# A change to a kernel

A Trainium2 kernel in raw Bass. Each change is traced through the code before it is run; then its result is given, and at the end why.

## The inputs

The reference program's inputs, by name, type and shape:

~~~text
x: float32 [4096, 128]
adj: float32 [4096, 4096]
L0_gnn_W_proj: float32 [128, 128]
L0_gnn_b_proj: float32 [128]
L0_gnn_W_gcn: float32 [128, 128]
L0_gnn_b_gcn: float32 [128]
L0_ffn_Wg: float32 [8, 128]
L0_ffn_bg: float32 [8]
L0_ffn_W1: float32 [8, 512, 128]
L0_ffn_b1: float32 [8, 512]
L0_ffn_W2: float32 [8, 128, 512]
L0_ffn_b2: float32 [8, 128]
~~~

## The kernel

This version passes the check below. Parts that the changes do not touch are left out, as marked.

~~~python
import numpy as np
import concourse.bass as bass
from concourse import mybir
from contextlib import ExitStack
P = 128
IW = 512
CK = 4
WS = 128.0
WX = 16.0
ROW = 130
TS = 256
def gnn_moe_layer(nc, x, adj_tiles, adj_rows, w_proj, b_proj, w_gcn, b_gcn,
                  w_gate, b_gate, w1, b1, w2, b2, out):
    fp32, bf16, fp16, i32 = mybir.dt.float32, mybir.dt.bfloat16, mybir.dt.float16, mybir.dt.int32
    ALU, ACT, AX = mybir.AluOpType, mybir.ActivationFunctionType, mybir.AxisListType
    N, D = x.shape
    C = N // P
    TOPK = 350
    EPS = 1e-5
    E, H = b2.shape[0], w1.shape[2]
    HB = H // P
    NB = N // IW
    NK = C // CK
    NBUF = 4
    R = 4
    SEG = P // R
    STEPS = 15
    SUB = IW // P
    PIECES = [(0, CK), (CK, 3 * CK), (3 * CK, C)]
    XG = 4
    Q = 2 * SUB
    RS = N + TS
    NF = 2 * N // TS
    NT = (2 * N // P + E) // 2
    NHALF = 2 * (NT - NF)
    NX = 8
# ... lines 37 to 45 left out
    ORDER = list(range(1, NB // 2 + 1)) + [0] + list(range(NB // 2 + 1, NB))
# ... lines 47 to 50 left out
    FIX = NK + OUT + 2
    STEP0 = FIX + 7
    TIE = STEP0 + STEPS
# ... lines 54 to 58 left out
    xs = nc.dram_tensor("routed_rows", (E * RS + TS, ROW), fp32).ap()
    ys = nc.dram_tensor("expert_rows", (2 * N, D), fp32).ap()
    ctx = ExitStack()
    with ctx:
        ctx.enter_context(nc.allow_low_precision(reason="counts of at most 128 are exact"))
        def sb(name, shape, dt=fp32):
            return ctx.enter_context(nc.sbuf_tensor(name, shape, dt))
        def sem(name):
            return ctx.enter_context(nc.semaphore(name))
# ... lines 68 to 75 left out
        marks = sb("marks", [P, 2, CK, IW], bf16)
        aug = sb("aug", [P, 2, 2, SUB, ROW])
# ... lines 78 to 84 left out
        ysb = a_flat[:, 2560:2560 + NX * TS].rearrange("p (n s d) -> p n s d", n=NX, s=2)
# ... lines 86 to 89 left out
        xmeta = sb("xmeta", [P, NT, 2, 2])
# ... lines 91 to 97 left out
        ones_bf = sb("ones_bf", [P, P], bf16)
        before = sb("before", [P, P], bf16)
        same_row = sb("same_row", [P, P], bf16)
        before_row = sb("before_row", [P, P], bf16)
        ones_h = sb("ones_h", [P, P], fp16)
# ... lines 103 to 138 left out
        rowval = sb("rowval", [P, P])
        rowsc = sb("rowsc", [P, P])
        rowbf = sb("rowbf", [P, 4, P], bf16)
# ... lines 142 to 146 left out
        cand = sb("cand", [P, 4], i32)
        ncand = sb("ncand", [P, 4], bf16)
# ... lines 149 to 158 left out
        eidx_i = sb("eidx_i", [P, SUB, E], i32)
# ... lines 160 to 162 left out
        ex = sb("ex", [P, SUB])
        p1 = sb("p1", [P, SUB])
        dest = sb("dest", [P, 2, C], i32)
        place = sb("place", [P, Q, E])
        slots = sb("slots", [P, 2, Q], i32)
        base = sb("base", [P, E])
        base_i = sb("base_i", [P, E], i32)
        pad = sb("pad", [P, 2, ROW])
        tnum_i = sb("tnum_i", [1, NTA, E], i32)
# ... lines 172 to 176 left out
        tiles_i = sb("tiles_i", [1, E], i32)
# ... lines 178 to 181 left out
        whole_i = sb("whole_i", [1, E], i32)
        first_e = sb("first_e", [1, N1], i32)
        first_r = sb("first_r", [1, N1], i32)
        tile_e = sb("tile_e", [1, NTA])
        tile_ei = sb("tile_ei", [1, NTA], i32)
        half_e = sb("half_e", [1, NHALF], i32)
        half_r = sb("half_r", [1, NHALF], i32)
# ... lines 189 to 193 left out
        tile_ri = sb("tile_ri", [1, NTA], i32)
        pad_i = sb("pad_i", [1, E], i32)
        bank = [ctx.enter_context(nc.psum_tensor(f"bank{i}", [P, 512], fp32)) for i in range(8)]
        ps_feat, ps_cnt = bank[0:2], bank[2:4]
        ps_x2, ps_xn = bank[4], bank[5]
# ... lines 199 to 204 left out
        in_stream, in_tiles = Space(ps_x2, ps_xn, bank[6]), Space(bank[5], bank[7], bank[7])
        def space(i):
            return in_tiles if i == NB - 1 else in_stream
        ps_ncand = bank[7][:, 0:4]
        ps_tie = bank[7][:, 8:10]
        ps_flag = bank[6][:, 200:202]
# ... lines 211 to 217 stand in the diff
            return bank[q + 2 * half]
        s_x = [sem(f"s_xpiece{i}") for i in range(len(PIECES))]
        s_w = sem("s_w")
        s_small = sem("s_small")
# ... lines 222 to 237 left out
        s_h2 = sem("s_h2")
        s_gp = sem("s_gp")
        s_g = sem("s_g")
        s_a = [sem(f"s_a{i}") for i in range(NBUF)]
# ... lines 242 to 248 stand in the diff
        s_cnt = sem("s_cnt")
        s_redo = sem("s_redo")
        s_flagged = sem("s_flagged")
        s_nflags = sem("s_nflags")
# ... lines 253 to 261 left out
        class RoundSems:
            def __init__(self, v):
# ... lines 264 to 268 left out
                self.part = sem("s_part" + v)
# ... lines 270 to 275 left out
                self.ft = sem("s_ft" + v)
                self.fix = sem("s_fix" + v)
        class RouteSems:
            def __init__(self, v):
# ... lines 280 to 285 stand in the diff
                self.cut = sem("s_cut" + v)
                self.ax = sem("s_ax" + v)
                self.r3 = sem("s_r3" + v)
                self.score = sem("s_score" + v)
                self.df = sem("s_df" + v)
                self.ex = sem("s_ex" + v)
                self.oh = sem("s_oh" + v)
                self.meta = sem("s_meta" + v)
                self.r4 = sem("s_r4" + v)
                self.sl = sem("s_sl" + v)
                self.scat = [sem(f"s_scat{i}" + v) for i in range(2)]
        early, general = RoundSems("_early"), RoundSems("_general")
        routed, rerouted = RouteSems(""), RouteSems("_again")
# ... lines 299 to 309 left out
        s_y = sem("s_y")
        s_yo = sem("s_yo")
        s_sc = [sem(f"s_sc{i}") for i in range(NX)]
        s_yl = [sem(f"s_yl{i}") for i in range(NK)]
        s_sum = sem("s_sum")
        s_out = sem("s_out")
        def fetch_rows(eng, f, r):
            eng.wait_ge(f.ids, r + 1)
            eng.sem_inc(s_spare, 1)
            for q in range(R):
                row = eng.value_load(ids[0:1, q:q + 1], min_val=0, max_val=N - 1)
                eng.dma_start(rowval[q * SEG:(q + 1) * SEG, :], adj_rows[bass.ds(row, 1), :]
                              .rearrange("o (s f) -> s (o f)", s=SEG)).then_inc(f.rows, 16)
        def loads_of(t):
            return sum(4 if v % NT >= NF else 2 for v in range(t % NX, t + 1, NX))
        def load_experts(nc, eng, table_e, t, n):
            return nc.values_load_multi_w_load_instructions(
                table_e[0:1, bass.ds(t, n)], engines=[eng.engine], min_val=0, max_val=E - 1,
# ... lines 328 to 332 left out
        def read_rounds(eng):
            eng.wait_ge(s_nr, 1)
            eng.sem_inc(s_spare, 1)
            return eng.value_load(nrounds[0:1, 0:1], min_val=1, max_val=N // R)
        def norm_scale(eng, link, c0, n):
# ... lines 338 to 347 left out
            for step in range(3):
                link(eng.tensor_tensor(tp, rs, rs, ALU.mult))
                link(eng.tensor_tensor(tp, tp, vr, ALU.mult))
                last = eng.scalar_tensor_tensor(rs, tp, 1.5, rs, ALU.add, ALU.mult)
# ... lines 352 to 356 left out
        def _(sp):
# ... lines 358 to 363 left out
            for n in range(NCH):
                if n >= NBUF:
                    sp.wait_ge(s_sq, n - NBUF + 1)
                    sp.wait_ge(s_raw, n - NBUF + 1)
                sp.dma_start(abuf[:, n % NBUF, :, :], adj_tiles[n // NK, n % NK, :, :, :]).then_inc(s_a[n % NBUF], 16)
# ... lines 369 to 387 left out
            def next_halves(run):
# ... lines 389 to 391 left out
                for j in range(NHALF):
# ... lines 393 to 398 left out
                    sp.dma_start(xmeta[:, t % NT, s, :], xs[bass.ds(row, P), D:ROW]).then_inc(s_xl[u], 16)
# ... lines 400 to 406 left out
            def last_loads(run, rs):
                sp.wait_ge(s_pads, 16 * ((run + 1) * E + 1))
                for i in range(2):
                    sp.wait_ge(rs.scat[i], NB // 2 * Q * 16)
# ... lines 411 to 423 left out
            sp.wait_ge(s_raw, NCH - NBUF + 1)
            for i in range(2):
                sp.wait_ge(routed.scat[i], SIX // 2 * Q * 16)
# ... lines 427 to 434 left out
            with sp.If(redo > 0):
# ... lines 436 to 443 left out
                for i in range(2):
                    sp.wait_ge(rerouted.scat[i], NB // 2 * Q * 16)
# ... lines 446 to 458 left out
            sp.wait_ge(s_out, NK * 16)
        @block.gpsimd
        def _(pool):
            links = [0]
            def link(ins):
                links[0] += 1
                ins.then_inc(s_pool, 1)
                pool.wait_ge(s_pool, links[0])
# ... lines 467 to 471 left out
            pool.dma_start(gate_b[:, :], b_gate.rearrange("(o e) -> o e", o=1).to_broadcast([P, E])).then_inc(s_small, 16)
# ... lines 473 to 480 left out
            pool.wait_ge(s_xn1, NK)
# ... lines 482 to 496 left out
            link(pool.affine_select(out=same_row[:, :].rearrange("p (r s) -> p r s", r=R),
                                    in_=ones_bf[:, :].rearrange("p (r s) -> p r s", r=R),
                                    compare_op=ALU.is_ge, fill=0.0, base=0, pattern=grid, channel_multiplier=1))
            link(pool.affine_select(out=same_row[:, :].rearrange("p (r s) -> p r s", r=R),
                                    in_=same_row[:, :].rearrange("p (r s) -> p r s", r=R),
                                    compare_op=ALU.is_ge, fill=0.0, base=SEG - 1, pattern=[[SEG, R], [0, SEG]],
# ... lines 503 to 505 left out
            pool.iota(dest[:, :, :].rearrange("p k (g c) -> p k g c", c=CK), [[CK, 2], [2 * IW, NK], [1, CK]], base=0,
                      channel_multiplier=2 * CK)
# ... lines 508 to 511 left out
            for b in range(STEPS):
                for k in range(4):
                    pool.memset(bits[:, b, k:k + 1], k << (2 * (STEPS - 1 - b)))
# ... lines 515 to 518 left out
            link(pool.memset(ncand[:, :], float(P)))
            pool.memset(pad[:, :, D:D + 1].bitcast(i32), NOWHERE).then_inc(s_padb, 1)
# ... lines 521 to 530 left out
            link(pool.tensor_scalar(b2_f[:, :, :], b2_f[:, :, :], WS, 0.0, ALU.mult, ALU.add))
# ... lines 532 to 541 left out
            def unit_column():
                pool.wait_ge(s_gp, NK)
                row = aug[:, :, :, :, 0:D].bitcast(fp16)
                pool.memset(row[:, :, :, :, 2 * D - 1:2 * D], 0.0)
                pool.memset(row[:, :, :, :, D - 1:D], 1.0).then_inc(s_one, 1)
            def bias_row():
                pool.wait_ge(s_b1, 2)
                pool.wait_ge(s_split, 2 * NPC)
                for v, dst in enumerate((w1h, w1l)):
# ... lines 551 to 564 stand in the diff
            bias_row()
            for i, b in enumerate(ORDER):
# ... lines 567 to 574 stand in the diff
            for t in range(NT):
                store_tile(t, t % NX)
                if t == LAST_SCATTER:
                    scatter(NB - 1, routed)
            redo = read_redo(pool)
            with pool.If(redo > 0):
                for u in range(NX):
                    pool.wait_ge(s_sc[u], ((NT - 1 - u) // NX + 1) * 32)
                for i in range(NB):
                    scatter(i, rerouted)
                for t in range(NT, 2 * NT):
                    store_tile(t, t % NX)
        @block.vector
        def _(dve):
            chain = [s_dve, 0]
            def link(ins):
                chain[1] += 1
                ins.then_inc(chain[0], 1)
                dve.wait_ge(chain[0], chain[1])
            def normal_group(g):
                if g >= XG:
                    dve.wait_ge(s_tr, g - XG + 1)
                for c in range(g * CK, (g + 1) * CK):
                    ins = dve.tensor_scalar(xnorm[g % XG][:, c % CK, :], xres[:, c, :], mean[:, c:c + 1],
                                            rstd[:, c:c + 1], ALU.subtract, ALU.mult)
                ins.then_inc(s_xn1, 1)
            for i, (c0, c1) in enumerate(PIECES):
                dve.wait_ge(s_x[i], 16)
                for c in range(c0, c1):
                    last = dve.bn_stats(stats[:, c, :], xres[:, c, :])
                link(last)
# ... lines 606 to 612 stand in the diff
                links[0] += 1
                ins.then_inc(f.chain, 1)
                dve.wait_ge(f.chain, r * CHAIN + links[0])
            def pick_rows(f, r, row):
                links[0] = 0
                rlink(f, r, dve.max(top[:, :], row))
                dve.tensor_scalar(ids[:, :], top[:, :], -1.0, 0.0, ALU.add, ALU.max).then_inc(f.ids, 1)
                dve.scalar_tensor_tensor(row, row, top[:, R - 1:R], row, ALU.is_lt, ALU.mult)
                rlink(f, r, dve.memset(thr[:, :], 0.0))
            def square_rows(f, r):
                dve.wait_ge(f.rows, (r + 1) * 16 * R)
                dve.scalar_tensor_tensor(rowval[:, :], rowval[:, :], 0.0, rowval[:, :], ALU.max, ALU.mult
                                         ).then_inc(f.rsq, 1)
            def count_candidates(f, r, b):
                rlink(f, r, dve.tensor_tensor(cand[:, :], bits[:, b, :], thr[:, :].bitcast(i32).to_broadcast([P, 4]),
# ... lines 628 to 637 stand in the diff
                                                     ALU.is_ge, ALU.mult))
                rlink(f, r, dve.tensor_reduce(thr[:, :], okc[:, :], AX.X, ALU.max))
            def count_ties(f, r):
                dve.tensor_scalar(rowgt[:, :], rowval[:, :], thr[:, 0:1], None, ALU.is_gt, ALU.add,
                                  accum_out=pair[:, 0:1])
                dve.tensor_scalar(roweq[:, :], rowval[:, :], thr[:, 0:1], None, ALU.is_equal, ALU.add,
                                  accum_out=pair[:, 1:2]).then_inc(f.part, 1)
                dve.wait_ge(f.part, (r + 1) * TOTS)
                rlink(f, r, dve.tensor_tensor_scan(rowsc[:, :], ones_f[:, :], roweq[:, :], 0.0, ALU.mult, ALU.add))
            def mask_rows(f, r):
                dve.wait_ge(f.tot, (r + 1) * TOTS)
                rlink(f, r, dve.tensor_scalar(need[:, :], ps_tie[:, 0:1], -1.0, float(TOPK), ALU.mult, ALU.add))
                rlink(f, r, dve.tensor_tensor(need[:, :], need[:, :], ps_tie[:, 1:2], ALU.subtract))
                rlink(f, r, dve.scalar_tensor_tensor(roweq[:, :], rowsc[:, :], need[:, 0:1], roweq[:, :],
                                                     ALU.is_le, ALU.mult))
                rlink(f, r, dve.tensor_tensor(rowgt[:, :], rowgt[:, :], roweq[:, :], ALU.add))
                dve.tensor_tensor(rowgt[:, :], rowgt[:, :], rowval[:, :], ALU.mult).then_inc(f.keep, 1)
# ... lines 655 to 657 left out
            def write_features(f, r):
                dve.wait_ge(f.fix, r + 1)
                dve.sem_inc(s_spare, 1)
                rows = [dve.value_load(ids[0:1, q:q + 1], min_val=0, max_val=N - 1) for q in range(R)]
                for q in range(R):
                    rlink(f, r, dve.tensor_copy(feat_t[:, bass.ds(rows[q], 1)], fixed[:, q:q + 1]))
                assert links[0] == CHAIN, links
            def spread(v):
                return v[:, :].rearrange("p (c o) -> p c o", o=1).to_broadcast([P, SUB, E])
            def first_of_max(src, m, onehot):
                link(dve.tensor_reduce(m[:, :], src, AX.X, ALU.max))
                link(dve.tensor_tensor(hit[:, :, :], src, spread(m), ALU.is_equal))
                link(dve.tensor_tensor(hit[:, :, :], hit[:, :, :], eidx[:, :, :], ALU.mult))
                link(dve.tensor_reduce(pick[:, :], hit[:, :, :], AX.X, ALU.max))
                return dve.tensor_tensor(onehot, eidx[:, :, :], spread(pick), ALU.is_equal)
            def add_features(i, b, rs):
# ... lines 674 to 679 left out
                for cc in range(SUB):
                    last = dve.bn_stats(stats[:, b * SUB + cc, :], xres[:, b * SUB + cc, :])
                link(last)
                norm_scale(dve, link, b * SUB, SUB).then_inc(rs.ns, 1)
            def normalise(i, b, rs):
                dve.wait_ge(rs.ns, i + 1)
                if i:
                    dve.wait_ge(rs.r2, i)
                    dve.wait_ge(rs.cut, 2 * i)
                for cc in range(SUB):
                    c = b * SUB + cc
                    last = dve.tensor_scalar(nrm[:, cc, :], xres[:, c, :], mean[:, c:c + 1],
                                             rstd[:, c:c + 1], ALU.subtract, ALU.mult)
                last.then_inc(rs.xn, 1)
            def cut_rows(i, rs):
                q = i % 2
                if i >= 2:
                    dve.wait_ge(rs.scat[q], i // 2 * Q * 16)
# ... lines 698 to 700 left out
                row = aug[:, q, 0, :, 0:D].bitcast(fp16)
                dve.tensor_copy(row[:, :, 0:D - 1], nrm[:, :, 0:D - 1]).then_inc(rs.cut, 1)
                dve.wait_ge(rs.cut, 2 * i + 1)
                dve.tensor_tensor(row[:, :, D:2 * D - 1], nrm[:, :, 0:D - 1], row[:, :, 0:D - 1], ALU.subtract
                                  ).then_inc(rs.cut, 1)
            def choose(i, b, rs):
                dve.wait_ge(rs.r3, i + 1)
                dve.tensor_tensor(scores[:, :, :], space(i).gate.rearrange("p (c e) -> p c e", e=E),
                                  gate_b[:, :].rearrange("p (o e) -> p o e", o=1).to_broadcast([P, SUB, E]), ALU.add
# ... lines 710 to 712 left out
                    dve.wait_ge(rs.r4, i)
                link(first_of_max(scores[:, :, :], m1, oh[:, 0:SUB, :]))
                link(dve.scalar_tensor_tensor(masked[:, :, :], oh[:, 0:SUB, :], -3.0e38, scores[:, :, :],
                                              ALU.mult, ALU.add))
# ... lines 717 to 732 stand in the diff
                link(dve.tensor_tensor(place[:, :, :], space(i).place,
                                       base[:, :].rearrange("p (o e) -> p o e", o=1).to_broadcast([P, Q, E]), ALU.add))
                link(dve.tensor_tensor(place[:, :, :], place[:, :, :], oh[:, :, :], ALU.mult))
                if i >= 2:
                    dve.wait_ge(rs.scat[q], i // 2 * Q * 16)
                dve.tensor_reduce(slots[:, q, :], place[:, :, :], AX.X, ALU.add)
                dve.tensor_tensor(base[:, :], base[:, :], space(i).total, ALU.add).then_inc(rs.sl, 1)
                dve.wait_ge(rs.sl, i + 1)
            def counts_out(ib):
                dve.wait_ge(s_pc, ib + 1)
                dve.tensor_copy(count[:, ib * SUB:(ib + 1) * SUB], counts_of(ib)).then_inc(s_cnt, 1)
            def mark_positive(n):
                ib, k = n // NK, n % NK
                mark, bits_in = marks[:, ib % 2, :, :], abuf[:, n % NBUF, :, :].bitcast(i32)
                dve.wait_ge(s_a[n % NBUF], (n // NBUF + 1) * 16)
                if k == 0:
                    if ib >= 2:
                        dve.wait_ge(s_pc, ib - 1)
                    dve.tensor_scalar(mark, bits_in, 1.0, None, ALU.min).then_inc(s_raw, 1)
# ... lines 752 to 762 stand in the diff
                    hi, lo = w2h[:, j, :, :].rearrange("p b d -> p (b d)"), w2l[:, j, :, :].rearrange("p b d -> p (b d)")
                    src = wstage[:, i % 4, :]
                    dve.wait_ge(s_wst[i % 4], (i // 4 + 1) * 16)
                    dve.tensor_scalar(hi, src, WS, None, ALU.mult).then_inc(s_whi, 1)
                    dve.wait_ge(s_whi, i + 1)
                    dve.scalar_tensor_tensor(lo, src, WS, hi, ALU.mult, ALU.subtract).then_inc(s_split, 1)
                else:
                    dve.wait_ge(s_fold, j + 1)
                    dve.tensor_copy(w1h[:, j, :], bank[4 + j % 2][:, :]).then_inc(s_whi, 1)
                    dve.wait_ge(s_whi, i + 1)
                    dve.tensor_tensor(w1l[:, j, :], bank[4 + j % 2][:, :], w1h[:, j, :], ALU.subtract
                                      ).then_inc(s_split, 1)
            def split_bias():
                dve.wait_ge(s_b1t, 1)
                link(dve.tensor_scalar(b1_f[:, :], bank[7][0:E * HB, 0:P], WX, None, ALU.mult))
# ... lines 778 to 780 left out
            def flag_rows():
# ... lines 782 to 784 left out
                dve.tensor_reduce(flagged[:, 0:1], flags[:, :], AX.X, ALU.add)
                dve.tensor_reduce(flagged[:, 1:2], flags[:, 0:SUB], AX.X, ALU.add).then_inc(s_flagged, 1)
            def decide_redo():
                dve.wait_ge(s_nflags, 1)
                link(dve.tensor_copy(nflags[:, :], ps_flag[0:1, :]))
                link(dve.tensor_scalar(nflags[:, 1:2], nflags[:, 1:2], float(R), None, ALU.min))
                dve.tensor_tensor(redo_i[:, :], nflags[:, 0:1], nflags[:, 1:2], ALU.subtract).then_inc(s_redo, 1)
            def find_tiles(expert, row, t0, rows, first):
# ... lines 793 to 795 left out
                link(dve.tensor_tensor(past[:, run, :], at,
                                       ends[:, :].rearrange("p (o e) -> p o e", o=1).to_broadcast(tt), ALU.is_ge))
                link(dve.tensor_reduce(tile_e[:, run], past[:, run, :], AX.X, ALU.add))
                link(dve.tensor_tensor(jump[:, run, :], past[:, run, :],
                                       skip[:, :].rearrange("p (o e) -> p o e", o=1).to_broadcast(tt), ALU.mult))
                link(dve.tensor_reduce(tile_r[:, run], jump[:, run, :], AX.X, ALU.add))
# ... lines 802 to 820 left out
            def last_tiles():
# ... lines 822 to 833 left out
                find_tiles(tile_ei[:, N1:NF], tile_ri[:, N1:NF], N1, TS, used_0).then_inc(s_tab, 1)
            def last_halves():
                link(dve.tensor_tensor(placed[:, 0:E], tiles[:, :], ends[:, :], ALU.subtract))
                link(dve.tensor_scalar(placed[:, 0:E], placed[:, 0:E], float(NF), 0.0, ALU.add, ALU.max))
# ... lines 838 to 842 left out
                link(dve.tensor_scalar(skip[:, :], halves[:, :], -float(P), float(RS), ALU.mult, ALU.add))
                link(dve.scalar_tensor_tensor(skip[:, :], placed[:, 1:E + 1], float(P), skip[:, :], ALU.mult, ALU.add))
                link(dve.tensor_tensor(halves[:, :], halves[:, :], placed[:, 0:E], ALU.subtract))
# ... lines 846 to 851 stand in the diff
                    if n == START[i] + AT_SECOND:
                        choose_second(i, b, routed)
            def route_steps(n):
                for i, b in enumerate(ORDER):
                    if n == START[i] + AT_ADD:
                        add_features(i, b, routed)
                    if n == START[i] + AT_NORM:
                        cut_rows(i, routed)
# ... lines 860 to 866 stand in the diff
                ready_steps(n)
                if n < NCH:
                    mark_positive(n)
# ... lines 870 to 872 left out
                if n == NK + 2:
                    split_bias()
                if NK <= n < NCH and n % NK == OUT + 1:
                    counts_out(n // NK - 1)
# ... lines 877 to 881 left out
                    dve.tensor_tensor(key0[:, :], key0[:, :], rowidf[:, 0:SUB], ALU.mult).then_inc(s_key0, 1)
                if n == FIX + 2:
                    dve.wait_ge(s_keyrow0, 16)
# ... lines 885 to 896 stand in the diff
                    rows_turned(early, 0)
                if n == TIE + 7:
                    write_features(early, 0)
# ... lines 900 to 910 left out
            for t in range(NT):
# ... lines 912 to 920 left out
                    last_tiles()
                if FFN + t == END + 1:
                    last_halves()
# ... lines 924 to 930 stand in the diff
                dve.tensor_tensor(key[:, :], flags[:, :], rowidf[:, :], ALU.mult).then_inc(s_key, 1)
                dve.wait_ge(s_keyrow, 16)
                link(dve.tensor_scalar(keyflag, keyrow, 0.0, None, ALU.is_gt))
                link(dve.tensor_reduce(nflag[:, :], keyflag, AX.X, ALU.add))
                link(dve.tensor_scalar(nflag[:, :], nflag[:, :], 1.0 / R, 0.5 - 0.5 / R, ALU.mult, ALU.add))
                dve.tensor_scalar(nrounds[:, :], nflag[:, :], 1.0, None, ALU.max).then_inc(s_nr, 1)
                rounds = read_rounds(dve)
                with dve.Fori(0, rounds) as r:
                    pick_rows(general, r, keyrow)
                    square_rows(general, r)
                    for b in range(STEPS):
                        count_candidates(general, r, b)
                        raise_threshold(general, r, b)
                    count_ties(general, r)
# ... lines 945 to 950 left out
                for i, b in enumerate(ORDER):
                    add_features(i, b, rerouted)
                    normalise(i, b, rerouted)
# ... lines 954 to 960 stand in the diff
                last_tiles()
                last_halves()
                for t in range(NT, 2 * NT):
                    cut_h(t, t % 2)
                chain[:] = before_if
            for g in range(NK):
                xb = xres[:, g * CK:(g + 1) * CK, :]
# ... lines 968 to 971 left out
        def _(act):
# ... lines 973 to 977 left out
            act.activation(ex[:, 0:1], ident[:, 0:1], ACT.Tanh)
# ... lines 979 to 986 left out
            def turned_out(g):
                act.wait_ge(s_tr, g + 1)
                act.activation(xnorm_t[:, g * IW:(g + 1) * IW], [ps_x2, ps_xn][g % 2][:, :], ACT.Copy
                               ).then_inc(s_trc, 1)
            def projected_out(g):
# ... lines 992 to 994 left out
                act.activation(h2t[:, g % 2, :], bank[6 + g % 2][:, :], ACT.Tanh, bias=bp_sb[:, 0:1]).then_inc(s_h2, 1)
            def gcn_out(g):
                act.wait_ge(s_gp, g + 1)
                act.activation(g_sb[:, g * CK:(g + 1) * CK, :],
                               ps_feat[1][:, :].rearrange("p (c d) -> p c d", c=CK), ACT.Copy).then_inc(s_g, 1)
# ... lines 1000 to 1006 left out
            def tanh_rows(f, r):
                act.wait_ge(f.rsq, r + 1)
                act.activation(rowval[:, :], rowval[:, :], ACT.Tanh).then_inc(f.val, 1)
            def features_out(f, r):
                act.wait_ge(f.fmm, r + 1)
                act.activation(fixrow[0:R, :], ps_fixrow, ACT.Copy).then_inc(f.frow, 1)
            def relu_rows(f, r):
                act.wait_ge(f.ft, r + 1)
                act.activation(fixed[:, :], ps_fixt[:, 0:R], ACT.Relu, bias=bg_sb[:, 0:1]).then_inc(f.fix, 1)
            def copy_norm(i, rs):
# ... lines 1017 to 1020 left out
                act.activation(xnt[:, :], space(i).xn[:, :], ACT.Copy).then_inc(rs.xt, 1)
                act.wait_ge(rs.cut, 2 * i + 2)
                act.activation(aug[:, q, 1, :, 0:D], aug[:, q, 0, :, 0:D], ACT.Copy).then_inc(rs.ax, 1)
            def exp_diff(i, rs):
                act.wait_ge(rs.df, i + 1)
                act.activation(ex[:, :], ex[:, :], ACT.Exp).then_inc(rs.ex, 1)
            def feat_out(ib):
                act.wait_ge(s_pe, (ib + 1) * NK)
                act.activation(feat_t[:, ib * IW:(ib + 1) * IW], ps_feat[ib % 2][:, :], ACT.Relu,
                               bias=bg_sb[:, 0:1]).then_inc(s_ev, 1)
            def route_steps(n):
                for i in range(NB):
                    if n == START[i] + AT_COPY:
                        copy_norm(i, routed)
                    if n == START[i] + AT_EXP:
                        exp_diff(i, routed)
            for n in range(FFN):
# ... lines 1038 to 1043 left out
                if n + 1 < NK:
                    gcn_out(n + 1)
                if n + 2 < NK:
                    projected_out(n + 2)
                if n + 3 < NK:
                    turned_out(n + 3)
                if n >= NK and n % NK == (OUT if n < NCH else 0):
                    if n // NK <= NB:
                        feat_out(n // NK - 1)
# ... lines 1053 to 1056 left out
                if n == FIX + 3:
                    fetch_rows(act, early, 0)
                if n == FIX + 6:
                    tanh_rows(early, 0)
                if n == TIE + 4:
                    features_out(early, 0)
                if n == TIE + 6:
                    relu_rows(early, 0)
# ... lines 1065 to 1071 stand in the diff
                                   ps_h(q, half)[:, :], ACT.Relu).then_inc(s_relu, 1)
# ... lines 1073 to 1083 stand in the diff
                    y_out(t - 1, (t - 1) % NX)
                route_steps(FFN + t)
            y_out(NT - 1, (NT - 1) % NX)
            redo = read_redo(act)
            with act.If(redo > 0):
# ... lines 1089 to 1093 left out
                for i in range(NB):
                    copy_norm(i, rerouted)
                    exp_diff(i, rerouted)
                for t in range(NT, 2 * NT):
                    relu_h(t, t % 2)
                    if t > NT:
                        y_out(t - 1, (t - 1) % NX)
                y_out(2 * NT - 1, (2 * NT - 1) % NX)
            for g in range(NK):
                act.wait_ge(s_sum, g + 1)
                act.dma_start(out[g * IW:(g + 1) * IW, :].rearrange("(c p) d -> p c d", p=P),
                              xres[:, g * CK:(g + 1) * CK, :]).then_inc(s_out, 16)
        @block.tensor
        def _(pe):
            def transposes(src, dst, done):
                for cc in range(CK):
                    last = pe.transpose(dst[:, cc * P:(cc + 1) * P], src(cc), ident[:, :])
                last.then_inc(done, 1)
            pe.wait_ge(s_ident, 1)
            def turn_group(g):
# ... lines 1114 to 1116 left out
                transposes(lambda cc: xnorm[g % XG][:, cc, :], [ps_x2, ps_xn][g % 2], s_tr)
            def project(g):
# ... lines 1119 to 1121 left out
                pe.matmul(bank[6 + g % 2][:, :], wp_sb[:, :], xnorm_t[:, g * IW:(g + 1) * IW],
                          start=True, stop=True).then_inc(s_proj, 1)
            def gcn(g):
# ... lines 1125 to 1127 left out
                for cc in range(CK):
                    last = pe.matmul(ps_feat[1][:, cc * P:(cc + 1) * P], h2t[:, g % 2, cc * P:(cc + 1) * P],
                                     wg_sb[:, :], start=True, stop=True)
                last.then_inc(s_gp, 1)
# ... lines 1132 to 1137 left out
            def total_candidates(f, r, b):
                pe.wait_ge(f.part, r * TOTS + b + 1)
                pe.matmul(ps_ncand, same_row[:, :], ncand[:, :], start=True, stop=True).then_inc(f.tot, 1)
            def total_ties(f, r):
                pe.wait_ge(f.part, (r + 1) * TOTS)
# ... lines 1143 to 1148 left out
            def row_features(f, r, cs=range(C)):
                pe.wait_ge(f.rtc, r + 1)
                for c in cs:
                    last = pe.matmul(ps_fixrow, row_t[:, c::SEG], g_sb[:, c, :], start=(c == 0), stop=(c == C - 1))
                if cs[-1] == C - 1:
                    last.then_inc(f.fmm, 1)
# ... lines 1155 to 1157 left out
            def features_back(i, b, rs):
                if i:
                    pe.wait_ge(rs.x2, i)
                transposes(lambda cc: feat_t[:, (b * SUB + cc) * P:(b * SUB + cc + 1) * P], space(i).x2, rs.r1)
            def normal_transpose(i, rs):
# ... lines 1163 to 1165 left out
                transposes(lambda cc: nrm[:, cc, :], space(i).xn, rs.r2)
            def gate(i, rs):
# ... lines 1168 to 1170 left out
                for cc in range(SUB):
                    dst = space(i).gate[:, cc * E:(cc + 1) * E]
                    last = pe.matmul(dst, xnt[:, cc * P:(cc + 1) * P], gate_w[:, :], start=True, stop=True)
                last.then_inc(rs.r3, 1)
            def places(i, rs):
# ... lines 1176 to 1178 left out
                for j in range(Q - 1):
                    n = Q - 1 - j
                    pe.matmul(ps_place[:, j + 1:, :], ones_bf[:, :],
                              oh[:, j:j + 1, :].to_broadcast([P, n, E]), start=False, stop=(j == Q - 2),
                              skip_group_check=True)
                for j in range(Q):
                    last = pe.matmul(ps_total, ones_bf[:, :], oh[:, j, :], start=(j == 0), stop=(j == Q - 1))
                last.then_inc(rs.r4, 1)
            def chunk_features(n):
                ib, k, buf = n // NK, n % NK, n % NBUF
                if k == 0 and ib >= 2:
                    pe.wait_ge(s_ev, ib - 1)
                if ib == 0:
                    pe.wait_ge(s_g, k + 1)
# ... lines 1193 to 1198 stand in the diff
            def block_counts(ib):
                if ib >= 2:
                    pe.wait_ge(s_cnt, ib - 1)
                if ib == 0:
# ... lines 1203 to 1212 stand in the diff
                pe.matmul(ps_flag, ones_bf[:, :], flagged[:, :], start=True, stop=True).then_inc(s_nflags, 1)
            def route_steps(n):
                for i, b in enumerate(ORDER):
                    if n == START[i]:
# ... lines 1217 to 1221 left out
                        features_back(i, b, routed)
                    if n == START[i] + AT_TURN:
                        normal_transpose(i, routed)
                    if n == START[i] + AT_GATE:
                        gate(i, routed)
                    if n == START[i] + AT_PLACE:
                        places(i, routed)
# ... lines 1229 to 1236 stand in the diff
                    turn_rows(early, 0)
                if n == TIE + 3:
                    row_features(early, 0, range(C // 2))
                if n == TIE + 4:
                    row_features(early, 0, range(C // 2, C))
                if n == TIE + 6:
                    turn_features(early, 0)
# ... lines 1244 to 1249 left out
                if n + 1 < NK:
                    gcn(n + 1)
                if n + 2 < NK:
                    project(n + 2)
                if n + 3 < NK:
                    turn_group(n + 3)
                if n == NK + 1:
                    pe.wait_ge(s_small, 80)
                    pe.transpose(bank[7][0:E * HB, 0:P], b1_sb[:, :], ident[:, :]).then_inc(s_b1t, 1)
                for j in range(NPC):
                    i = NPC + j
                    if n == WAT[i] - 1:
                        if j == 0:
                            pe.wait_ge(s_one, 1)
                            pe.wait_ge(s_trc, NK)
# ... lines 1265 to 1267 left out
                        pe.matmul(bank[4 + j % 2][:, :], fold[:, :], wstage[:, i % 4, :], start=True, stop=True
                                  ).then_inc(s_fold, 1)
            def layer1(t, q, es, fresh=False):
                u, n = t % NX, TS // len(es)
                pe.wait_ge(s_xl[u], loads_of(t) * 16)
                for hb in range(HB):
                    if not fresh and hb % 2 == 0:
                        pe.wait_ge(s_hs, (t - 2) * 2 + hb // 2 + 1)
                    for s, e in enumerate(es):
                        dst = ps_h(q, hb // 2)[:, hb % 2 * TS + s * n:hb % 2 * TS + (s + 1) * n]
                        hi = w1h[:, bass.ds(e, 1), hb * P:(hb + 1) * P].rearrange("p o h -> p (o h)")
                        lo = w1l[:, bass.ds(e, 1), hb * P:(hb + 1) * P].rearrange("p o h -> p (o h)")
                        rows = slice(s * n, (s + 1) * n)
                        pe.matmul(dst, hi, xhl[:, u, 0, rows], start=True, stop=False)
                        pe.matmul(dst, hi, xhl[:, u, 1, rows], start=False, stop=False)
                        last = pe.matmul(dst, lo, xhl[:, u, 0, rows], start=False, stop=True)
                    if hb % 2:
# ... lines 1285 to 1295 stand in the diff
                        if g == 0 and hb % 2 == 0:
                            pe.wait_ge(s_hs, t * 2 + hb // 2 + 1)
# ... lines 1298 to 1309 stand in the diff
                experts = {t: [e] for t, e in enumerate(load_experts(nc, pe, first_e, 0, NX))}
                layer1(run * NT, run * NT % 2, experts[0], fresh=not run)
                for t in range(NT):
                    beside(t)
                    now, after = run * NT + t, run * NT + t + 1
# ... lines 1315 to 1317 left out
                    if t + 1 == NF:
# ... lines 1319 to 1321 left out
                        for j in range(NHALF // 2):
                            experts[NF + j] = es[2 * j:2 * j + 2]
                    elif t + 1 < NF and (t + 1 == N1 or (t + 1) % NX == 0):
                        table_e, end = (first_e, N1) if t + 1 < N1 else (tile_ei, NF)
# ... lines 1326 to 1328 left out
                    if t + 1 < NT:
# ... lines 1330 to 1342 left out
            with pe.If(redo > 0):
                rounds = read_rounds(pe)
                with pe.Fori(0, rounds) as r:
                    for b in range(STEPS):
                        total_candidates(general, r, b)
# ... lines 1348 to 1352 left out
                for i, b in enumerate(ORDER):
                    features_back(i, b, rerouted)
                    normal_transpose(i, rerouted)
                    gate(i, rerouted)
                    places(i, rerouted)
                expert_tiles(1, lambda t: None)
def kernel(**inputs):
# ... lines 1360 to 1363 left out
    N = adj.shape[0]
    C = N // P
    w1, w2, b1 = a["L0_ffn_W1"], a["L0_ffn_W2"], a["L0_ffn_b1"]
    E, H, D = w1.shape
# ... lines 1368 to 1389 left out
~~~

## The check

Each version is built for the chip and then run in the instruction-level simulator with its race detector on. The run must end, and the outputs must be finite and agree with the reference within bounds. A version can fail by a data race, a semaphore race, a deadlock, NaN or inf, wrong values, a read of memory that it has not written, or a refusal by the build. The simulator fills memory that was never written with NaN and refuses most reads of bytes that still belong to an earlier tile.

## Change 1, to the kernel above

~~~diff
--- before.py
+++ after.py
@@ -211,7 +211,9 @@
         ps_rowt = bank[7][:, 128:256]
         ps_fixrow = bank[7][0:R, 256:256 + D]
         ps_fixt = bank[7][:, 384:384 + P]
-        ps_y = bank[4][:, 0:2 * D]
+        ps_y, ps_y2 = bank[4][:, 0:2 * D], bank[5][:, 0:D]
+        def y_half(t, s):
+            return ps_y2 if s and t % NT >= NF else ps_y[:, s * D:(s + 1) * D]
         def counts_of(ib):
             return bank[6][:, 192:192 + SUB] if ib == NB - 1 else ps_cnt[ib % 2][:, 0:SUB]
         def ps_h(q, half):
@@ -242,7 +244,6 @@
         s_sq = sem("s_sq")
         s_t = sem("s_t")
         s_raw = sem("s_raw")
-        s_ind = sem("s_ind")
         s_pe = sem("s_pe")
         s_pc = sem("s_pc")
         s_ev = sem("s_ev")
@@ -280,6 +281,7 @@
                 self.r1 = sem("s_r1" + v)
                 self.x2 = sem("s_x2" + v)
                 self.ns = sem("s_ns" + v)
+                self.to = sem("s_to" + v)
                 self.xn = sem("s_xn" + v)
                 self.r2 = sem("s_r2" + v)
                 self.xt = sem("s_xt" + v)
@@ -551,14 +553,20 @@
                     pool.dma_start(dst[P - 1:P, :, :].rearrange("o e (b p) -> o (e b) p", p=P),
                                    b1_h[:, v, :].rearrange("r (o p) -> r o p", o=1)).then_inc(s_b1row, 16)
             def scatter(i, rs):
+                q, b = i % 2, ORDER[i]
+                pool.wait_ge(rs.cut, 2 * i + 2)
+                for k in range(2):
+                    last = pool.tensor_copy(aug[:, q, k, :, D].bitcast(i32), dest[:, k, b * SUB:(b + 1) * SUB])
+                last.then_inc(rs.to, 1)
+                pool.wait_ge(rs.to, i + 1)
                 pool.wait_ge(rs.sl, i + 1)
                 pool.wait_ge(rs.meta, i + 1)
                 pool.wait_ge(rs.ax, i + 1)
                 for k in range(2):
                     for cc in range(SUB):
                         pool.indirect_dma_start(
-                            xs, bass.IndirectOffsetOnAxis(ap=slots[:, i % 2, k * SUB + cc:k * SUB + cc + 1], axis=0),
-                            aug[:, i % 2, k, cc, :], None).then_inc(rs.scat[i % 2], 16)
+                            xs, bass.IndirectOffsetOnAxis(ap=slots[:, q, k * SUB + cc:k * SUB + cc + 1], axis=0),
+                            aug[:, q, k, cc, :], None).then_inc(rs.scat[q], 16)
             unit_column()
             for i in range(12, 2 * NPC):
                 load_weights(i)
@@ -567,8 +575,8 @@
                 if i:
                     scatter(i - 1, routed)
             def store_tile(t, u):
-                pool.wait_ge(s_yo, t + 1)
                 for s in range(2):
+                    pool.wait_ge(s_yo, t * 2 + s + 1)
                     pool.indirect_dma_start(
                         ys, bass.IndirectOffsetOnAxis(ap=xmeta[:, t % NT, s, 0:1].bitcast(i32), axis=0),
                         ysb[:, u, s, :], None, bounds_check=2 * N - 1, oob_is_err=False).then_inc(s_sc[u], 16)
@@ -606,7 +614,7 @@
                 link(norm_scale(dve, link, c0, c1 - c0))
                 for g in range(c0 // CK, c1 // CK):
                     normal_group(g)
-            CHAIN = 2 + 3 * STEPS + 1 + 4 + R
+            CHAIN = 2 + 4 * STEPS + 1 + 4 + R
             TOTS = STEPS + 1
             links = [0]
             def rlink(f, r, ins):
@@ -628,10 +636,10 @@
                                               ALU.bitwise_or))
                 if b == 0:
                     dve.wait_ge(f.val, r + 1)
-                for k in range(1, 4):
-                    last = dve.tensor_scalar(rowbf[:, k, :], rowval[:, :], cand[:, k:k + 1].bitcast(fp32), None,
-                                             ALU.is_ge, ALU.add, accum_out=ncand[:, k:k + 1])
-                last.then_inc(f.part, 1)
+                rlink(f, r, dve.tensor_tensor(
+                    rowbf[:, 1:4, :], rowval[:, :].rearrange("p (o s) -> p o s", o=1).to_broadcast([P, 3, P]),
+                    cand[:, 1:4].bitcast(fp32).rearrange("p (k o) -> p k o", o=1).to_broadcast([P, 3, P]), ALU.is_ge))
+                dve.tensor_reduce(ncand[:, 1:4], rowbf[:, 1:4, :], AX.X, ALU.add).then_inc(f.part, 1)
             def raise_threshold(f, r, b):
                 dve.wait_ge(f.tot, r * TOTS + b + 1)
                 rlink(f, r, dve.scalar_tensor_tensor(okc[:, :], ps_ncand, float(TOPK), cand[:, :].bitcast(fp32),
@@ -717,16 +725,12 @@
             def choose_second(i, b, rs):
                 first_of_max(masked[:, :, :], m2, oh[:, SUB:Q, :]).then_inc(rs.oh, 1)
                 dve.tensor_tensor(ex[:, :], m2[:, :], m1[:, :], ALU.subtract).then_inc(rs.df, 1)
-            def probabilities(i, b, rs):
+            def probabilities(i, rs):
                 q = i % 2
-                for k in range(2):
-                    dve.tensor_copy(aug[:, q, k, :, D].bitcast(i32), dest[:, k, b * SUB:(b + 1) * SUB])
                 dve.wait_ge(rs.ex, i + 1)
-                link(dve.tensor_scalar(p1[:, :], ex[:, :], 1.0, None, ALU.add))
-                link(dve.reciprocal(p1[:, :], p1[:, :]))
-                link(dve.tensor_scalar(p1[:, :], p1[:, :], 1.0 / (WS * WX), None, ALU.mult))
-                dve.tensor_copy(aug[:, q, 0, :, D + 1], p1[:, :])
-                dve.tensor_tensor(aug[:, q, 1, :, D + 1], ex[:, :], p1[:, :], ALU.mult).then_inc(rs.meta, 1)
+                link(dve.tensor_scalar(p1[:, :], ex[:, :], 1.0, WS * WX, ALU.add, ALU.mult))
+                link(dve.reciprocal(aug[:, q, 0, :, D + 1], p1[:, :]))
+                dve.tensor_tensor(aug[:, q, 1, :, D + 1], ex[:, :], aug[:, q, 0, :, D + 1], ALU.mult).then_inc(rs.meta, 1)
             def assign(i, rs):
                 q = i % 2
                 dve.wait_ge(rs.r4, i + 1)
@@ -752,11 +756,6 @@
                 else:
                     dve.wait_ge(s_raw, n)
                     dve.scalar_tensor_tensor(mark, bits_in, 1.0, mark, ALU.min, ALU.add).then_inc(s_raw, 1)
-                if k == NK - 1:
-                    dve.wait_ge(s_raw, n + 1)
-                    dve.tensor_tensor(mark[:, 0:2, :], mark[:, 0:2, :], mark[:, 2:4, :], ALU.add).then_inc(s_ind, 1)
-                    dve.wait_ge(s_ind, 2 * ib + 1)
-                    dve.tensor_tensor(mark[:, 0, :], mark[:, 0, :], mark[:, 1, :], ALU.add).then_inc(s_ind, 1)
             def split_piece(i):
                 j = i % NPC
                 if i < NPC:
@@ -846,6 +845,12 @@
                 link(dve.tensor_tensor_scan(ends[:, :], ones_f[0:1, 0:E], halves[:, :], 0.0, ALU.mult, ALU.add))
                 find_tiles(half_e[:, :], half_r[:, :], 0, P, placed_0).then_inc(s_half, 1)
             def ready_steps(n):
+                if STEP0 < n <= TIE:
+                    raise_threshold(early, 0, n - STEP0 - 1)
+                if STEP0 <= n < TIE:
+                    count_candidates(early, 0, n - STEP0)
+                if n == TIE:
+                    count_ties(early, 0)
                 for i, b in enumerate(ORDER):
                     if n == START[i] + AT_NORM:
                         normalise(i, b, routed)
@@ -860,7 +865,7 @@
                     if n == START[i] + AT_CHOOSE:
                         choose(i, b, routed)
                     if n == START[i] + AT_PROB:
-                        probabilities(i, b, routed)
+                        probabilities(i, routed)
                     if n == START[i] + AT_ASSIGN:
                         assign(i, routed)
             for n in range(FFN):
@@ -885,12 +890,6 @@
                     pick_rows(early, 0, keyrow0[:, :])
                 if n == FIX + 5:
                     square_rows(early, 0)
-                if STEP0 < n <= TIE:
-                    raise_threshold(early, 0, n - STEP0 - 1)
-                if STEP0 <= n < TIE:
-                    count_candidates(early, 0, n - STEP0)
-                if n == TIE:
-                    count_ties(early, 0)
                 if n == TIE + 1:
                     mask_rows(early, 0)
                 if n == TIE + 2:
@@ -924,7 +923,7 @@
             redo = read_redo(dve)
             with dve.If(redo > 0):
                 chain[:], before_if = [s_dve2, 0], chain[:]
-                dve.wait_ge(s_yo, NT)
+                dve.wait_ge(s_yo, 2 * NT)
                 for i in range(2):
                     dve.wait_ge(routed.scat[i], NB // 2 * Q * 16)
                 link(dve.tensor_copy(base[:, :], base_i[:, :]))
@@ -954,7 +953,7 @@
                     cut_rows(i, rerouted)
                     choose(i, b, rerouted)
                     choose_second(i, b, rerouted)
-                    probabilities(i, b, rerouted)
+                    probabilities(i, rerouted)
                     assign(i, rerouted)
                     if i == SIX - 1:
                         first_tiles()
@@ -1065,7 +1064,7 @@
                 route_steps(n)
             def relu_h(t, q, fresh=False):
                 if not fresh:
-                    act.wait_ge(s_y, t - 1)
+                    act.wait_ge(s_y, (t - 1) * 2)
                 for half in range(2):
                     act.wait_ge(s_h, t * 2 + half + 1)
                     act.activation(hh[:, q, half * 2:half * 2 + 2, :].rearrange("p h s -> p (h s)"),
@@ -1073,11 +1072,10 @@
             def y_out(t, u):
                 if t >= NX:
                     act.wait_ge(s_sc[u], t // NX * 32)
-                act.wait_ge(s_y, t + 1)
                 for s in range(2):
-                    last = act.activation(ysb[:, u, s, :], ps_y[:, s * D:(s + 1) * D], ACT.Copy,
-                                          scale=xmeta[:, t % NT, s, 1:2])
-                last.then_inc(s_yo, 1)
+                    act.wait_ge(s_y, t * 2 + s + 1)
+                    act.activation(ysb[:, u, s, :], y_half(t, s), ACT.Copy,
+                                   scale=xmeta[:, t % NT, s, 1:2]).then_inc(s_yo, 1)
             for t in range(NT):
                 relu_h(t, t % 2, fresh=t < 2)
                 if t:
@@ -1193,6 +1191,8 @@
                 pe.wait_ge(s_t, n + 1)
                 for cc in range(CK):
                     c = k * CK + cc
+                    if STEP0 <= n < TIE and cc == CK // 2:
+                        total_candidates(early, 0, n - STEP0)
                     last = pe.matmul(ps_feat[ib % 2][:, :], g_sb[:, c, :], tbuf[:, buf, cc, :],
                                      start=(c == 0), stop=(c == C - 1))
                 last.then_inc(s_pe, 1)
@@ -1203,10 +1203,11 @@
                     pe.wait_ge(s_const, 1)
                 if ib == NB - 1:
                     pe.wait_ge(routed.sl, NB - 1)
-                pe.wait_ge(s_ind, 2 * ib + 2)
+                pe.wait_ge(s_raw, (ib + 1) * NK)
                 for s in range(SUB):
-                    last = pe.matmul(counts_of(ib)[:, s:s + 1], marks[:, ib % 2, 0, s * P:(s + 1) * P],
-                                     ones_bf[:, 0:1], start=True, stop=True)
+                    for cc in range(CK):
+                        last = pe.matmul(counts_of(ib)[:, s:s + 1], marks[:, ib % 2, cc, s * P:(s + 1) * P],
+                                         ones_bf[:, 0:1], start=(cc == 0), stop=(cc == CK - 1))
                 last.then_inc(s_pc, 1)
             def total_flagged():
                 pe.wait_ge(s_flagged, 1)
@@ -1229,8 +1230,6 @@
             for n in range(FFN):
                 if NK <= n < NCH and n % NK == OUT:
                     block_counts(n // NK - 1)
-                if STEP0 < n <= TIE:
-                    total_candidates(early, 0, n - 1 - STEP0)
                 if n == TIE + 1:
                     total_ties(early, 0)
                 if n == TIE + 2:
@@ -1285,11 +1284,12 @@
                         last.then_inc(s_h, 1)
             def layer2(t, q, es, fresh=False):
                 if not fresh:
-                    pe.wait_ge(s_yo, t)
+                    pe.wait_ge(s_yo, t * 2)
                 n = 2 // len(es)
                 for g, e in enumerate(es):
                     at = range(g * n, (g + 1) * n)
-                    pe.matmul(ps_y[:, g * n * D:(g + 1) * n * D].rearrange("p (s d) -> p s d", s=n), ones_h[:, :],
+                    y = ps_y if n == 2 else y_half(t, g)
+                    pe.matmul(y.rearrange("p (s d) -> p s d", s=n), ones_h[:, :],
                               b2_hl[:, bass.ds(e, 1), :].to_broadcast([P, n, D]), start=True, stop=False,
                               skip_group_check=True)
                     for hb in range(HB):
@@ -1298,12 +1298,12 @@
                         hi = w2h[:, bass.ds(e, 1), hb, :].rearrange("p o d -> p (o d)")
                         lo = w2l[:, bass.ds(e, 1), hb, :].rearrange("p o d -> p (o d)")
                         for s in at:
-                            dst = ps_y[:, s * D:(s + 1) * D]
+                            dst = y_half(t, s)
                             hs, ls = hh[:, q, hb, s * P:(s + 1) * P], hl[:, q, hb, s * P:(s + 1) * P]
                             pe.matmul(dst, hs, hi, start=False, stop=False, skip_group_check=True)
                             pe.matmul(dst, hs, lo, start=False, stop=False, skip_group_check=True)
                             last = pe.matmul(dst, ls, hi, start=False, stop=(hb == HB - 1), skip_group_check=True)
-                last.then_inc(s_y, 1)
+                    last.then_inc(s_y, n)
             def expert_tiles(run, beside):
                 pe.wait_ge(s_first, run + 1)
                 pe.sem_inc(s_spare, 1)
~~~

### Trace

**Step 1. Hunks in order.**
- `ps_y2` takes bank 5 columns 0:D, and `y_half(t, s)` picks it for s = 1 when `t % NT >= NF`.
- `s_ind` goes; `RouteSems.to` comes (two semaphores).
- `scatter` gains two Pool copies of `dest` into `aug[..., D]`, with waits on `rs.cut` and `rs.to`.
- `store_tile` waits `s_yo` per half.
- `CHAIN` rises from 3 to 4 links per step.
- `count_candidates` becomes a broadcast `tensor_tensor` into `rowbf[:, 1:4]` plus a `tensor_reduce` into `ncand[:, 1:4]`.
- `probabilities` loses the `dest` copies and writes the reciprocal straight into `aug[..., D + 1]`.
- `mark_positive` loses its folding adds.
- Early raise/count/ties move into `ready_steps`.
- `s_yo` and `s_y` thresholds double in the redo branch, `relu_h`, `y_out` and `layer2`.
- `total_candidates(early)` moves into the middle of `chunk_features`; `block_counts` sums four slices.

**Step 2. s_y and s_yo counts.** With one expert, `n = 2`, the `g` loop runs once and `last.then_inc(s_y, n)` adds 2. With two experts each `g` adds 1. Tile t therefore takes s_y from 2t to 2t+2. `y_out` waits 2t+1, then 2t+2: t = 0 gives 1, 2; t = NF gives 2NF+1 after g = 0 alone. `relu_h` waits `(t - 1) * 2`, which is tile t-2 complete, as the two-slot `hh` needs. `y_out` adds 1 to s_yo per half; `layer2` waits 2t, so all halves of t-1 have been read. `store_tile` waits 2t+s+1, and the redo branch waits `2 * NT`. All printed uses agree.

**Step 3. Is an increment of 2 on a matmul legal?** The Trainium skill's key constraints say compute semaphores step by 1. This is worded as a usage constraint beside the DMA's 16, and no printed line shows the builder refusing another amount. No wait depends on an intermediate value there, since one writer moves s_y from 2t to 2t+2. It remains a small build risk.

**Step 4. Bank 5 in the tiles.** `in_tiles` uses `bank[5]` as x2 for the last routed block. Can a half tile's `start=True` in bank 5 meet `add_features` still reading there? Half tiles take their rows after the last block is placed: `last_loads` waits `rs.scat[i]` at `NB // 2 * Q * 16`, and each scatter follows `rs.sl`, which the vector queue raises after that block's `add_features`. `layer1` waits `s_xl`, so bank 5 is free. In the redo, `dve.wait_ge(s_yo, 2 * NT)` stands before the rounds, and PE's rerouting needs features from those rounds; ACT's last bank 5 read is earlier. `ps_h` uses banks 0–3. The split gains something too: ACT reads bank 4 after g = 0 while PE writes bank 5, so there is no shared bank. Next tile's bank 4 write waits `s_yo, t * 2`.

For n = 2, `y` is the 2D-wide `ps_y` and `y_half` returns its slices because `t % NT < NF`; for n = 1, `y_half(t, g)` is D wide and the rearrange has s = 1. Shapes match.

**Step 5. Pool copies in `scatter`.** Who wrote `dest`? Pool's own `iota`, and the later `link(pool.memset(ncand...))` makes Pool wait past it. Is the previous scatter from the same q still reading? `pool.wait_ge(rs.cut, 2 * i + 2)` follows `cut_rows(i)`, which for i >= 2 waits `rs.scat[q]` at `i // 2 * Q * 16`: i = 2 waits for Q DMAs of i = 0. In the redo, for i = 0 and 1, the vector queue has waited for all `routed.scat` first. `rs.to` is raised once per i on the second copy; the Pool queue is FIFO, and Pool waits i+1 before issuing the DMA.

ACT copies columns 0:D and the vector engine writes D+1 at the same time; Pool writes only D. The bytes are disjoint. Operands are int32 [P, SUB] in SBUF on both sides, legal on Pool. Could Pool block the cycle? cut precedes sl for a block in vector order, and sl was waited for already.

**Step 6. `probabilities`.** p1 becomes (ex + 1) · 2048, its reciprocal is 1/(2048(1 + ex)): the same value as before up to rounding. Both earlier results are linked before being read, so `ex * aug[..., D + 1]` sees a finished write. The slot is free because the vector queue passed the scat wait in `cut_rows`. The removed `dest` copies are replaced by Pool's, waited for through `rs.to`.

**Step 7. `count_candidates`.** `cand` is written under `rlink`; the compare is under `rlink`; the reduce raises `f.part` once. Operands are [P, 3, P] with zero steps, all SBUF; `rowbf[:, 1:4, :]` is [P, 3, P]. The bf16 sum of at most 128 is exact, under `allow_low_precision`. Links per round: 2 + 15·4 + 1 + 4 + R, since each step has cand, compare, okc and thr. That equals the new `CHAIN`, so the assert holds and general rounds start at r·CHAIN. Rewriting `rowbf` or `cand` at b+1 follows the `f.tot` wait, hence the reduce.

**Step 8. The early schedule.** At n = STEP0 the vector engine counts b = 0 in `ready_steps`; PE, in chunk STEP0 at cc = 2, waits f.part 1 and raises f.tot. At STEP0+1 the vector engine raises b = 0, then counts b = 1. At TIE it raises b = 14, and `count_ties` brings f.part to 16; PE's `total_ties` comes at TIE+1. Is there a cycle? PE chunk n needs a count from the top of vector step n, which needs only chunk n-1's middle. The chunk's own input depends, through `s_raw, n - NBUF + 1`, on marks from earlier steps. `square_rows` at FIX+5 and tanh at FIX+6 precede STEP0 = FIX+7. The dependency moves forward. The call of `chunk_features` is left out; its `s_g, k + 1` and `s_t, n + 1` waits fit an argument equal to the step.

The middle matmul writes `ps_ncand` in bank 7, while the open feature group is in bank 0 or 1, so its start flag clears nothing of that group. `split_bias` read bank 7 at NK+2, before STEP0.

**Step 9. Counts.** Chunk n = ib·NK + NK-1 brings s_raw to (ib+1)·NK, exactly the new wait. Each column runs cc = 0..3 with start at 0 and stop at 3, one column finished before the next start, so clearing the bank's bits harms no partial sum. Marks are small integers, exact in bf16; the four slices sum to the same count. Overwriting marks at ib+2 waits `s_pc, ib - 1`, after these matmuls. The removed waits on `s_ind` guarded only the removed adds.

**Step 10. Weighing.** No certain fault is found. The riskiest new access is the half-tile write of bank 5, closed by `last_loads` waiting on all scatters and `layer1` on `s_xl`. Residual doubt lies in the increment of 2 and in unprinted users of `s_yo` or `s_y`. The forecast is a pass.

Verdict before the run: it passes the check (chance of passing: 80 in 100).

### Result

The version passed the check. It also gave the right result on a Trainium2 chip.

## Why change 1 passed

A near version failed with a data race:

~~~text
PsumBankConflict: PSUM bank conflict (core 0): Activation READ(bank4) and the earlier PE WRITE(bank4) both use PSUM bank 4, partitions 0-31, and nothing orders them: the earlier instruction is PE instruction #1990 and engine Activation is only synchronized with PE instructions through #1986.
Prior Instruction I-11980 :  PE Matmult out=[dt.float32@bank4_set+128:[[512, 128], [1, 128]]] in=[dt.float16@w2h_set:R[PE_tmp_11974][[4096, 128], [1, 128]], dt.float16@tbuf_set+2176:[[16384, 128], [1, 128]]] start_tensor_calc=False stop_tensor_calc=False tile_size=(128, 128) tile_position=(0, 0) 
[cut]
~~~

From that version to this one:

~~~diff
--- before.py
+++ after.py
@@ -212,5 +212,7 @@
         ps_fixrow = bank[7][0:R, 256:256 + D]
         ps_fixt = bank[7][:, 384:384 + P]
-        ps_y = bank[4][:, 0:2 * D]
+        ps_y, ps_y2 = bank[4][:, 0:2 * D], bank[5][:, 0:D]
+        def y_half(t, s):
+            return ps_y2 if s and t % NT >= NF else ps_y[:, s * D:(s + 1) * D]
         def counts_of(ib):
             return bank[6][:, 192:192 + SUB] if ib == NB - 1 else ps_cnt[ib % 2][:, 0:SUB]
@@ -1073,5 +1075,5 @@
                 for s in range(2):
                     act.wait_ge(s_y, t * 2 + s + 1)
-                    act.activation(ysb[:, u, s, :], ps_y[:, s * D:(s + 1) * D], ACT.Copy,
+                    act.activation(ysb[:, u, s, :], y_half(t, s), ACT.Copy,
                                    scale=xmeta[:, t % NT, s, 1:2]).then_inc(s_yo, 1)
             for t in range(NT):
@@ -1287,5 +1289,6 @@
                 for g, e in enumerate(es):
                     at = range(g * n, (g + 1) * n)
-                    pe.matmul(ps_y[:, g * n * D:(g + 1) * n * D].rearrange("p (s d) -> p s d", s=n), ones_h[:, :],
+                    y = ps_y if n == 2 else y_half(t, g)
+                    pe.matmul(y.rearrange("p (s d) -> p s d", s=n), ones_h[:, :],
                               b2_hl[:, bass.ds(e, 1), :].to_broadcast([P, n, D]), start=True, stop=False,
                               skip_group_check=True)
@@ -1296,5 +1299,5 @@
                         lo = w2l[:, bass.ds(e, 1), hb, :].rearrange("p o d -> p (o d)")
                         for s in at:
-                            dst = ps_y[:, s * D:(s + 1) * D]
+                            dst = y_half(t, s)
                             hs, ls = hh[:, q, hb, s * P:(s + 1) * P], hl[:, q, hb, s * P:(s + 1) * P]
                             pe.matmul(dst, hs, hi, start=False, stop=False, skip_group_check=True)
~~~

The easiest place to break was the half tile, where one ACT read may now start before PE has finished the tile. With two experts, `n = 2 // len(es)` is 1, so `last.then_inc(s_y, n)` raises `s_y` by 1 after each half: `act.wait_ge(s_y, t * 2 + s + 1)` lets ACT read the first half after g = 0 while PE goes on with g = 1.

In the near version both halves lay in `ps_y`, bank 4. Its message shows PE writing `bank4_set+128`, 128 columns wide, which is the second half, while ACT reads bank 4 with PE synchronized only through #1986 against #1990. ACT's columns are cut off; the first half is likely.

Disjoint columns do not help. The Trainium skill's PSUM page says any two engines on one bank and 32-partition quadrant at once collide, and the message applies that rule to partitions 0-31.

Here `y_half` puts the second half of tiles with `t % NT >= NF` in bank 5, used alike by the bias matmul, the products and the ACT read. Full tiles keep bank 4 but raise `s_y` by 2 only after both halves. Bank 4 is rewritten only after `pe.wait_ge(s_yo, t * 2)`. The old kernel was protected by its single `s_y` increment after the whole tile. The near version on a chip: not run.

The trace in hindsight. The forecast was right. Step 4 decided it: "ACT reads bank 4 after g = 0 while PE writes bank 5", which is the near version's fault avoided.

Step 9 has two false statements. "Overwriting marks at ib+2 waits `s_pc, ib - 1`": in the code ib is the overwriting block, so block ib+2 waits for ib + 1. "The removed waits on `s_ind` guarded only the removed adds": `pe.wait_ge(s_ind, 2 * ib + 2)` also guarded the count matmuls, and `s_raw` now does.

Step 3's doubt is settled: the build took the increment of 2, and the chip run gave the right result. Step 4's chain from `last_loads` to `s_xl`, and Step 8's `chunk_features` call, rested partly on left-out lines.

To carry over. When a semaphore is split so that a reader on another engine may start on part of a PSUM result, check that the part still being written lies in another bank (or quadrant), since disjoint columns of one bank still collide.
